# A change to a kernel

A Trainium2 kernel in raw Bass. Each change is traced through the code before it is run; then its result is given, and at the end why.

## The inputs

The reference program's inputs, by name, type and shape:

~~~text
x: float32 [100000, 32]
src: int32 [25000]
dst: int32 [25000]
edge_type_86: int32 [25000]
L1_gnn_theta: float32 [5]
L2_gnn_weight: float32 [16, 32, 32]
L2_gnn_w_comp: float32 [86, 16]
L2_gnn_self_loop_weight: float32 [32, 32]
L2_gnn_A1_w: float32 [32, 32]
L2_gnn_A1_b: float32 [32]
L2_gnn_A2_w: float32 [32, 32]
L2_gnn_A2_b: float32 [32]
L2_gnn_rel_emb: float32 [86, 32]
~~~

## The kernel

This version passes the check below. Parts that the changes do not touch are left out, as marked.

~~~python
import concourse.bass as bass
from concourse import mybir
from contextlib import ExitStack
import math
N = 100000
E = 25000
D = 32
NREL, NBAS = 86, 16
L1_STEPS, L3_STEPS = 4, 10
ALPHA = 0.1
EPS = 1e-5
P = 128
EC = -(-E // P)
EW = EC * D
NCOL = -(-N // P)
NPAD = P * NCOL
PADNODE = NPAD - 1
FAR = 1.0e6
MAGIC = 12582912.0
PAYLOAD = D + 1
SC = 256
UC = 512
HALF = 50048
APART = 256
SPAD, DPAD = -14000, 115000
DROWS_U = P * EC // UC
DSKIP = P * SC - P * EC
LATE_KEY = 30000
W = 64
GW1, GW = 64, 60
SPLIT = 32768.0
W2S = {"l1": 14, "l3": 12}
W2 = max(W2S.values())
W3 = 4
ROWW = D + 1
OWNW = D + 5
X2W = D + 1
LAST_ROWS = E - (P - 1) * EC
DCH = 39
DCHUNKS = 20
DROWS = DCH * DCHUNKS
TAIL_P, TAIL_C = 32, 5
assert P * DROWS + TAIL_P * TAIL_C == N
L2_PARTS = ((0, 100), (100, EC))
XS_PARTS = ((0, 140), (140, 180), (180, EC))
OWN_PARTS = ((0, 180), (180, EC))
L2_TURNS = ((0, 24), (24, EC // 4))
FREE_ROWS, ROWS_PACE = 24, 1.25
FREE_SENDS, SENDS_BESIDE = 40, 150
FILLS_LISTING, FILLS_PLACING = 20, 16
AHEAD = 13
SORT_PACE = (("sorting", "merging", 3), ("merging", "resorting", 2), ("resorting", "sorted", 3))
LIST_LINKS = 3
FEED = 40
FEEDS = tuple((k, min(k + FEED, EC)) for k in range(0, EC, FEED))
UNROLL = 4
TURNS = DCHUNKS // UNROLL
EARLY = 2
def build(nc, x, src, dst, etype, theta, w_basis, w_comp, w_self, a1t, a1b, a2t, a2b, rel, out):
    f32, f16, i32 = mybir.dt.float32, mybir.dt.float16, mybir.dt.int32
    ALU, ACT, AX = mybir.AluOpType, mybir.ActivationFunctionType, mybir.AxisListType
    V, S, T, G = nc.vector, nc.scalar, nc.tensor, nc.gpsimd
    sorted_dram = nc.dram_tensor("sorted_keys", (P * SC, 1), f32, kind="Internal").ap()
    words_dram = [nc.dram_tensor(f"group_words{k}", (2 * P * SC, 1), i32, kind="Internal").ap() for k in range(2)]
    back_dram = nc.dram_tensor("source_ends", (P * SC, 1), f32, kind="Internal").ap()
    pay_dram = nc.dram_tensor("payload_by_dst", (P * EC, PAYLOAD), f32, kind="Internal").ap()
    u1_dram = nc.dram_tensor("l1_rows", (P * EC, D), f32, kind="Internal").ap()
    x2_dram = nc.dram_tensor("x2_rows", (P * EC, X2W), f32, kind="Internal").ap()
    u3_dram = nc.dram_tensor("l3_rows", (P * EC, D), f32, kind="Internal").ap()
    tables = {}
    for lay in ("l1", "l3"):
        for name, n, w in (("own", P * EC, OWNW), ("first", P * EC, ROWW), ("own_listed", P * W, OWNW),
                           ("second", P * W, ROWW), ("third", P * W2S[lay], D)):
            tables[lay, name] = nc.dram_tensor(f"{lay}_{name}_rows", (n, w), f32, kind="Internal").ap()
    links_dram = nc.dram_tensor("l3_link_rows", (P * W2S["l3"], ROWW), f32, kind="Internal").ap()
    ctx = ExitStack()
    with ctx:
        def sb(name, cols, dt=f32, parts=P):
            return ctx.enter_context(nc.sbuf_tensor(name, [parts, cols], dt))
        def sem(name):
            return ctx.enter_context(nc.semaphore(name))
        pay = sb("pay", EC * OWNW)
        mf = sb("mf", 2 * EW + 4 * D)
# ... lines 84 to 87 left out
        def rows(ap):
            return ap.rearrange("p (c f) -> p c f", f=D)
        PAY = pay[:, 0:EC * PAYLOAD].rearrange("p (c w) -> p c w", w=PAYLOAD)
        M_f, F_f = mf[:, 0:EW], mf[:, EW:2 * EW]
        M, F = rows(M_f), rows(F_f)
        XY = mf[:].rearrange("p (c w) -> p c w", w=2 * D)
        XDW = xd_t[:].rearrange("p (c w) -> p c w", w=X2W)
        X2T = z_t[:].rearrange("p (c w) -> p c w", w=X2W)
        XD, XS, Z, OUT = XDW[:, :, 0:D], rows(xs_t[:]), rows(z_t[:, 0:EW]), rows(out_t[:])
        U_f = pay[:, 0:EW]
        U = rows(U_f)
# ... lines 99 to 101 left out
        def col(n):
            return c[n][:, 0:EC]
# ... lines 104 to 145 left out
        RC = NBAS + 3 * D
# ... lines 147 to 155 left out
        def at(a, n, dt=f32):
            return mf[:, a:a + n] if dt == f32 else mf[:, a:a + n].bitcast(dt)
        UA, UB, UT = (at(k * UC, UC) for k in range(3))
# ... lines 159 to 165 left out
        SCR = [at(s_at + k * UC, UC) for k in range(8)]
        SCRI = [at(s_at + k * UC, UC, i32) for k in range(8)]
        pat_at = s_at + 8 * UC
        PAT = [at(pat_at + k * SC, SC) for k in range(8)]
        SORTED = at(pat_at + 8 * SC, SC)
        assert pat_at + 9 * SC <= 2 * EW + 4 * D
        w_at = 3 * UC
        WS1, WS2, WD1, WD2 = (at(w_at + k * EC, EC, i32) for k in range(4))
        WX = at(w_at + 4 * EC, SC, i32)
        BACK = at(w_at + 4 * EC + SC, EC, i32)
        BACKF = at(w_at + 4 * EC + SC, EC)
        DW = DCH * D
        def chunks(tile):
            return [tile[:, b * DW:(b + 1) * DW] for b in range(4)]
        dense_x = [chunks(z_t), chunks(z_t), chunks(out_t)]
        def dense_temps(wide, narrow):
            return ([[wide[:, (2 * k + b) * DW:(2 * k + b + 1) * DW] for b in range(2)] for k in range(2)]
                    + [[narrow[:, (2 * k + b) * DCH:(2 * k + b + 1) * DCH] for b in range(2)] for k in range(3)])
        EARLY_IN, LATE_IN, MIDDLE_IN = range(3)
# ... lines 185 to 187 left out
        OWNT = ownt_f.rearrange("p (c w) -> p c w", w=OWNW)
        first_f = mf[:, 0:EC * ROWW]
        FIRST = first_f.rearrange("p (c w) -> p c w", w=ROWW)
# ... lines 191 to 199 left out
        kept_keys = kept[:, k2:k3].rearrange("p (q w) -> p q w", w=ROWW)[:, :, D]
        assert EC * ROWW + kept_w <= 2 * EW + 4 * D and EW + P <= EC * X2W
        Zc, Tc = (rows(pay[:, k * CW:(k + 1) * CW]) for k in range(2))
        second_f = mf[:, 0:W * ROWW]
        SECOND = second_f.rearrange("p (q w) -> p q w", w=ROWW)
# ... lines 205 to 212 left out
        LINK = link_f.rearrange("p (q w) -> p q w", w=ROWW)
        v_at += W2 * ROWW
        got_f = z_t[:, v_at:v_at + W3 * ROWW]
        GOT = got_f.rearrange("p (q w) -> p q w", w=ROWW)
        v_at += W3 * ROWW
        V3, V3T = (rows(z_t[:, v_at + k * W3 * D:v_at + (k + 1) * W3 * D]) for k in range(2))
        x4c_at = 4 * DW
        assert x4c_at <= EC * OWNW and v_at + 2 * W3 * D <= EW
        def placing(tile, w, wo, nv):
            hot = tile[:, 0:w * P // 2].bitcast(f16).rearrange("p (q j) -> p q j", j=P)
            given = tile[:, w * P // 2:w * P // 2 + w * wo * nv].bitcast(f16).rearrange("p (q c d) -> p q c d", c=wo, d=2 * nv)
            assert w * P // 2 + w * wo * nv <= EW
            return hot, given
        place_eq = Tc.rearrange("p c f -> p (c f)").bitcast(f16)
# ... lines 227 to 249 left out
        rxy_high, rxy_low = (w16[:, o7 + (2 + k) * RC:o7 + (3 + k) * RC] for k in range(2))
        assert o6 + NBAS * D + 2 * RC <= x4c_at
        sprod = rows(pay[:, o5:o5 + 4 * D])
        psum = ctx.enter_context(nc.psum_tensor("psum", [P, 4096], f32))
        ps = [psum[:, 1024 * k:1024 * k + 1024] for k in range(4)]
        MEAN, SCALE = ps[3][:, 0:EC], ps[3][:, EC:2 * EC]
        FED = [psum[:, 1536 * b:1536 * b + FEED * D] for b in range(2)]
# ... lines 257 to 260 left out
        MISC = ps[3][:, 768:768 + P]
        CAR = ps[3][:, 768 + P:768 + P + D]
        PLACED = ps[0][:, 0:4 * W2]
        PAIRS = ps[1][:, 0:W3 * P]
        TURNED = ps[2][:, 0:W3 * D]
# ... lines 266 to 269 left out
        SEMS = """padded weights_in pool_filled pool_consts dve_setup dve
# ... lines 271 to 276 left out
            u1_ready u1_stored m1_in l1_chain s2_ready s2_stored s_final
            x2src_in0 x2src_in1 x2dst_in0 x2dst_in1 l2_oh l2_xin l2_xy l2_tr l2_tc l2_mm l2_cs l2_prod l2_done l2_sprod l2_scored gate_in gate_out
            list_in list_out fits1_set fits_set listed_in listed_out
            l1_zero l1_own_ready l1_own_stored l1_own_in l1_first_ready l1_first_stored l1_first_in
# ... lines 281 to 291 left out
            def __init__(self, eng, sm, base=0, loop=None, per=0):
                self.eng, self.sm, self.n, self.base, self.loop, self.per = eng, sm, 0, base, loop, per
            def at(self, n):
                v = self.base + n
                return v if self.loop is None else self.loop * self.per + v
            def __call__(self, ins):
                self.n += 1
                ins.then_inc(self.sm, 1)
                self.eng.wait_ge(self.sm, self.at(self.n))
            def many(self, inss):
                self.n += 1
                inss[-1].then_inc(self.sm, 1)
                self.eng.wait_ge(self.sm, self.at(self.n))
        def bc(ap, n=D):
            return ap.unsqueeze(2).to_broadcast([ap.shape[0], ap.shape[1], n])
        def bf(ap, n=EC):
            return ap.unsqueeze(1).to_broadcast([ap.shape[0], n, ap.shape[1]])
        @block.sync
        def _(sp):
            sp.wait_ge(s["padded"], 1)
            full = P - 16
            def by_rows(tile, arr, landed):
                sp.dma_start(tile[0:full, 0:EC], arr[0:full * EC].rearrange("(p c) -> p c", c=EC)).then_inc(landed, 16)
                sp.dma_start(tile[full:P - 1, 0:EC],
                             arr[full * EC:(P - 1) * EC].rearrange("(p c) -> p c", c=EC)).then_inc(landed, 16)
                sp.dma_start(tile[P - 1:P, 0:LAST_ROWS],
                             arr[(P - 1) * EC:E].rearrange("(p c) -> p c", p=1)).then_inc(landed, 16)
# ... lines 319 to 340 left out
            def flat(dram, first, count, parts):
                return dram[first:first + count].rearrange("(p c) w -> p (c w)", p=parts)
# ... lines 343 to 361 left out
            def listed_tables(lay, parts):
                for k, (lo, hi) in enumerate(parts):
                    sp.wait_ge(s[lay + "_own_ready"], k + 1)
                    sp.dma_start(tables[lay, "own"].rearrange("(p c) w -> p c w", p=P)[:, lo:hi, :],
                                 OWNT[:, lo:hi, :]).then_inc(s[lay + "_own_stored"], 16)
                sp.wait_ge(s[lay + "_first_ready"], 1)
                sp.dma_start(tables[lay, "first"].rearrange("(p c) w -> p (c w)", p=P), first_f).then_inc(s[lay + "_first_stored"], 16)
            def later_tables(lay):
                sp.wait_ge(s[lay + "_second_ready"], 1)
                sp.dma_start(tables[lay, "second"].rearrange("(p c) w -> p (c w)", p=P), second_f).then_inc(s[lay + "_second_stored"], 16)
                sp.wait_ge(s[lay + "_listed_ready"], 1)
                sp.dma_start(tables[lay, "own_listed"].rearrange("(p c) w -> p (c w)", p=P), own1_f).then_inc(s[lay + "_listed_stored"], 16)
# ... lines 374 to 404 left out
            with sp.Else():
                with sp.Fori(0, L3_STEPS) as i:
                    sp.wait_ge(s["u3_ready"], i + 1)
                    sp.dma_start(u3_dram.rearrange("(p c) w -> p (c w)", p=P), U_f).then_inc(s["u3_stored"], 16)
        marks = {}
        @block.vector
        def _(dve):
            link = Chain(dve, s["dve"])
            marks.clear()
            def tt(o, a, b, op):
                return V.tensor_tensor(o, a, b, op)
            def ts(o, a, s1, s2, op0, op1=None):
                return V.tensor_scalar(o, a, s1, s2, op0, op1) if op1 is not None else V.tensor_scalar(o, a, s1, None, op0)
            def roots(sin, sout):
                count = [0]
                def root(chain, o, a, w=EC):
                    count[0] += 1
                    V.tensor_copy(c["sq_in"][:, 0:w], a).then_inc(s[sin], 1)
                    dve.wait_ge(s[sout], count[0])
                    chain(V.reciprocal(o, c["sq_out"][:, 0:w]))
                return root
# ... lines 426 to 443 left out
            def with_fed(step):
                for k, (lo, hi) in enumerate(FEEDS):
                    dve.wait_ge(s["fed"], feeds[0] + 1)
                    feeds[0] += 1
                    step(lo, hi, rows(FED[k % 2][:, 0:(hi - lo) * D])).then_inc(s["fed_used"], 1)
                dve.wait_ge(s["fed_used"], feeds[0])
            def scaled_by(out, a, column):
                link(V.tensor_copy(MEAN, column))
                return tt(out, a, bc(MEAN), ALU.mult)
            def layernorm_of(xin, hout, tmp, chain, root, w=EC):
                m, v = c["st1"][:, 0:w], c["st2"][:, 0:w]
                chain(V.tensor_reduce(m, xin, AX.X, ALU.add))
                chain(ts(m, m, 1.0 / D, None, ALU.mult))
                chain(tt(tmp, xin, bc(m), ALU.subtract))
                chain(tt(hout, tmp, tmp, ALU.mult))
                chain(V.tensor_reduce(v, hout, AX.X, ALU.add))
                chain(ts(v, v, 1.0 / D, EPS, ALU.mult, ALU.add))
                root(chain, m, v, w)
                chain(V.scalar_tensor_tensor(out=hout, in0=tmp, scalar=0.0, in1=bc(m), op0=ALU.max, op1=ALU.mult))
            def root(o, a):
                root_main(link, o, a)
# ... lines 465 to 498 left out
            def pairs(a, d):
                v = a.rearrange("p (n two d) -> p n two d", two=2, d=d)
                return v[:, :, 0, :], v[:, :, 1, :]
            def swap_parts(out, a, dist):
                for k in range(0, P, 2 * dist):
                    link(V.tensor_copy(out[k:k + dist], a[k + dist:k + 2 * dist]))
                    link(V.tensor_copy(out[k + dist:k + 2 * dist], a[k:k + dist]))
            def exchange_parts(o, a, other, dist, mask=None):
                swap_parts(other, a, dist)
                todo = []
                for k in range(0, P, 2 * dist):
                    lo, hi = slice(k, k + dist), slice(k + dist, k + 2 * dist)
                    todo.append(tt(o[lo], a[lo], other[lo], ALU.min))
                    todo.append(tt(o[hi], a[hi], other[hi], ALU.max))
                    if mask is not None:
                        todo.append(tt(mask[lo], a[lo], other[lo], ALU.is_gt))
                        todo.append(tt(mask[hi], other[hi], a[hi], ALU.is_gt))
                link.many(todo)
            def exchange(o, a, d, mask=None):
                (alo, ahi), (olo, ohi) = pairs(a, d), pairs(o, d)
                todo = [tt(olo, alo, ahi, ALU.min), tt(ohi, alo, ahi, ALU.max)]
                if mask is not None:
                    todo.append(tt(mask.rearrange("p (n d) -> p n d", d=d), alo, ahi, ALU.is_gt))
                link.many(todo)
            def merge_level(bufs, other, top, masks=None):
# ... lines 524 to 528 left out
                if top >= first:
                    link(V.transpose(bufs[1], bufs[0]))
                    bufs.reverse()
                    for j in range(min(top, first + 4), first - 1, -1):
                        exchange(bufs[1], bufs[0], 2 ** (j - first), m(j))
                        bufs.reverse()
                    link(V.transpose(bufs[1], bufs[0]))
                    bufs.reverse()
                for j in range(min(top, first - 1), -1, -1):
                    exchange(bufs[1], bufs[0], 2 ** j, m(j))
                    bufs.reverse()
            def sort_rows(first):
# ... lines 541 to 543 left out
                for level in range(1, 16):
                    merge_level(bufs, other, level - 1)
                    a = bufs[0]
                    if level <= 6:
                        link(tt(a, a, PAT[level], ALU.mult))
                    elif level == 7:
                        link(V.scalar_tensor_tensor(out=a, in0=a, scalar=psign[:, 0:1], in1=PAT[7], op0=ALU.mult, op1=ALU.mult))
                    elif level <= 13:
                        link(ts(a, a, psign[:, level - 1:level], None, ALU.mult))
                    elif level == 14:
                        link(ts(a, a, psign[:, 6:7], None, ALU.mult))
                return bufs[0]
# ... lines 556 to 633 left out
            for end, count, out in ((runS, leftS_, UA), (runD, leftD, UB)):
                oi, ci = out.bitcast(i32), isS.bitcast(i32)
                link(ts(oi, end, float(P * EC - 1), None, ALU.min))
                link(ts(oi, oi, 15, None, ALU.logical_shift_left))
                link(V.tensor_copy(ci, count))
# ... lines 639 to 657 left out
            def words_turned():
                for k in range(2):
                    link(V.transpose(temps2[k].bitcast(f32), words[k].bitcast(f32)))
                    words[k], temps2[k] = temps2[k], words[k]
# ... lines 662 to 673 left out
            def split(word, end, count):
                link(ts(inti, word, 15, None, ALU.logical_shift_right))
                if end is not None:
                    link(V.tensor_copy(end, inti))
                link(ts(inti, word, 32767, None, ALU.bitwise_and))
                link(V.tensor_copy(count, inti))
# ... lines 680 to 689 left out
            link(V.scalar_tensor_tensor(out=icols["outD"][:], in0=col("tmp"), scalar=FAR, in1=col("tmp2"), op0=ALU.mult, op1=ALU.add))
            marks["resorting"] = link.n
            sortedi = SORTED.bitcast(i32)
            ends, place = SCRI[1][:, 0:SC], SCR[5][:, 0:SC]
            link(ts(ends, sortedi, 32767, None, ALU.bitwise_and))
            link(V.tensor_copy(SCR[6][:, 0:SC], ends))
            dve.wait_ge(s["low_ready"], 1)
            link(ts(place, SCR[6][:, 0:SC], float(APART - 1 - (APART + LATE_KEY)), None, ALU.add))
# ... lines 698 to 704 left out
            dve.wait_ge(s["words_x_in"], 16)
            link(ts(ends, WX, 15, None, ALU.logical_shift_right))
            last, lasti = place, SCRI[5][:, 0:SC]
            link(V.tensor_copy(last, ends))
            link(V.scalar_tensor_tensor(out=last, in0=where[:, 0:SC], scalar=back_row, in1=last, op0=ALU.add, op1=ALU.is_equal))
            link(tt(last, last, late, ALU.mult))
            link(ts(lasti, last, 32768.0, None, ALU.mult))
            link(tt(ends, ends, lasti, ALU.bitwise_or))
            dve.wait_ge(s["words_stored"], 32)
            link(tt(UA.bitcast(i32)[:, 0:SC], backi, ends, ALU.bitwise_or))
            V.tensor_copy(SORTED, sort_rows(UA[:, 0:SC])).then_inc(s["back_ready"], 1)
            dve.wait_ge(s["back_in"], 16)
# ... lines 717 to 732 left out
            root(col("dis"), col("cont"))
            marks["sorted"] = link.n
            dve.wait_ge(s["xdst_in"], 16 * EC)
            U3 = rows(pay[:, 0:EW])
# ... lines 737 to 746 left out
            def dense_pair(slots, pn, cn, chain, number, place=EARLY_IN):
# ... lines 748 to 750 left out
                X = [dense_x[place][sl][0:pn, 0:w] for sl in slots]
# ... lines 752 to 783 left out
            PER = 2 * 2 * (3 * 5 + 2 + 2)
            def turn_half(i, h, chain, place):
                dve.wait_ge(s[f"dense_in{h}"], 32 * i + 32)
                dense_pair([2 * h, 2 * h + 1], P, DCH, chain, lambda l, b: 12 * i + (3 + 6 * h + 2 * l + b + 1), place)
            def dense_turns(first, last, place):
                with dve.Fori(first, last) as i:
                    ch = Chain(dve, s["dense_chain"], tail_chain.n, i, PER)
                    for h in range(2):
                        turn_half(i, h, ch, place)
                    assert ch.n == PER, ch.n
                dve.wait_ge(s["dense_done"], UNROLL * last + 1)
            dense_turns(0, EARLY, EARLY_IN)
            seg = [0]
            def segments():
                seg[0] += 1
                kn = col("kn")
                link(V.memset(c["cont"][:], 0.0))
                link(tt(c["cont"][:, 1:EC], kn[:, 1:EC], kn[:, 0:EC - 1], ALU.is_equal))
                link(ts(col("head"), kn, kn[:, 0:1], None, ALU.is_equal))
                V.tensor_copy(small[:, 0:1], kn[:, 0:1]).then_inc(s["keys_in"], 1)
                dve.wait_ge(s["keys_out"], seg[0])
                link(V.scalar_tensor_tensor(out=wcarry[:], in0=MISC, scalar=kn[:, EC - 1:EC], in1=upper[:],
                                            op0=ALU.is_equal, op1=ALU.mult))
            def segment_sums(chain, m, ins, outs, number, tmp):
                chain.many([V.tensor_tensor_scan(Z[:, :, f], col("cont"), m[:, :, f], 0.0, ALU.mult, ALU.add)
                            for f in range(D)])
                V.tensor_copy(last_row, Z[:, EC - 1, :]).then_inc(ins, 1)
                dve.wait_ge(outs, number)
                chain(tt(tmp, bf(CAR), bc(col("head")), ALU.mult))
                chain(tt(Z, Z, tmp, ALU.add))
            listed = [0]
            def ask(column):
                listed[0] += 1
                V.tensor_copy(small[:, 3:4], column).then_inc(s["list_in"], 1)
                dve.wait_ge(s["list_out"], listed[0])
# ... lines 819 to 884 left out
            def ranked(act, w, wo):
                place = c["sq_in"][:, 0:w]
                link(V.tensor_tensor_scan(place, act, act, 0.0, ALU.add, ALU.max))
                ask(place[:, w - 1:w])
                link(V.tensor_reduce(small[:, 1:2], MISC, AX.X, ALU.add))
                link(ts(small[:, 1:2], small[:, 1:2], P * wo + 0.5, float(EC), ALU.is_gt, ALU.mult))
                link(tt(most_listed[:], most_listed[:], small[:, 1:2], ALU.max))
                link(V.tensor_copy(small[:, 0:1], CAR[:, 0:1]))
                link(V.scalar_tensor_tensor(out=place, in0=place, scalar=small[:, 0:1], in1=act, op0=ALU.add, op1=ALU.mult))
                return place
            def spread(place, act, values, w, wo, tile):
                nv = len(values)
                hot, given = placing(tile, w, wo, nv)
                part, line = c["st1"][:, 0:w], c["st2"][:, 0:w]
                cells = place_eq[:, 0:w * wo].rearrange("p (q c) -> p q c", c=wo)
                d_at = 2 * W * W2
# ... lines 901 to 908 left out
                link(V.tensor_copy(digits[:, nv:2 * nv, :], digiti))
                link(ts(part, place, 1.0 / wo, -0.5 / wo - 0.5, ALU.mult, ALU.add))
                link(ts(part, part, MAGIC, None, ALU.add))
                link(ts(part, part, MAGIC, None, ALU.subtract))
                link(V.scalar_tensor_tensor(out=line, in0=part, scalar=-float(wo), in1=place, op0=ALU.mult, op1=ALU.add))
                link(tt(cells, iota_p[:, 1:wo + 1].unsqueeze(1).to_broadcast([P, w, wo]), bc(line, wo), ALU.is_equal))
                link.many([tt(hot, iota_p[:].unsqueeze(1).to_broadcast([P, w, P]), bc(part, P), ALU.is_equal)]
                          + [tt(given[:, :, :, d], cells, bc(digits[:, d, :], wo), ALU.mult) for d in range(2 * nv)])
                V.memset(small[:, 2:3], 0.0).then_inc(s["place_in"], 1)
            def gathered_up(out, wo, nv):
                placed[0] += 1
                dve.wait_ge(s["place_out"], placed[0])
                both = c["tmp"][:, 0:2 * nv * wo]
                link(V.tensor_copy(both, PLACED[:, 0:2 * nv * wo]))
                both = both.rearrange("p (c d) -> p c d", d=2 * nv)
                link(V.scalar_tensor_tensor(out=out, in0=both[:, :, 0:nv], scalar=128.0, in1=both[:, :, nv:2 * nv],
                                            op0=ALU.mult, op1=ALU.add))
# ... lines 926 to 959 left out
            def sums_of(chain, w, m, z, cont, carry_in, number):
                chain.many([V.tensor_tensor_scan(z[:, :, f], cont, m[:, :, f], 0.0, ALU.mult, ALU.add) for f in range(D)])
                V.tensor_copy(last_row, z[:, w - 1, :]).then_inc(s[carry_in], 1)
                dve.wait_ge(s[carry_in], number)
# ... lines 964 to 966 left out
            V.memset(kept_keys, FAR).then_inc(s["l1_zero"], 1)
            def source_norm(part):
                lo, hi = XS_PARTS[part]
                dve.wait_ge(s[f"xsrc_in{part}"], 16 * (hi - lo))
                layernorm(XS[:, lo:hi, :], M[:, lo:hi, :], OUT[:, lo:hi, :], w=hi - lo)
            source_norm(0)
            marks["listing"] = link.n
            dve.wait_ge(s["payload_in"], 16 * EC)
            link(V.tensor_copy(icols["l1"][:], PAY[:, :, D]))
            compact_edges(PAY[:, :, D], col("send"), wt)
            segment_sums(link, PAY[:, :, 0:D], s["carry_in"], s["carry_out"], 1, OUT)
            marks["summed"] = link.n
            link(V.tensor_copy(OWNT[:, :, D], col("l3S")))
            link(V.tensor_copy(OWNT[:, :, D + 1], col("dis")))
# ... lines 981 to 983 left out
            def first_layer(lo, hi):
                xs, z, o, norm = XS[:, lo:hi, :], Z[:, lo:hi, :], OUT[:, lo:hi, :], bc(col("nsrc")[:, lo:hi], D)
                link(tt(o, M[:, lo:hi, :], norm, ALU.mult))
                link(tt(z, z, o, ALU.add))
                link(tt(z, z, norm, ALU.mult))
                link(tt(xs, xs, z, ALU.add))
                V.tensor_copy(OWNT[:, lo:hi, 0:D], xs).then_inc(s["l1_own_ready"], 1)
# ... lines 991 to 1035 left out
            with dve.If(longest <= GW1):
# ... lines 1037 to 1053 left out
                def l1_step(i, m):
                    ch = Chain(dve, s["l1c_chain"], base_n + i * PER2)
                    sums_of(ch, w2, m, z2, cn2, "l1c_carry_in", i + 1)
                    dve.wait_ge(s["l1c_carry_out"], i + 1)
                    ch(tt(t2, bf(CAR, w2), bc(hd2), ALU.mult))
                    ch(tt(z2, z2, t2, ALU.add))
                    ch(tt(z2, z2, bc(ds2), ALU.mult))
                    if i < L1_STEPS - 2:
                        tt(u2, z2, bc(ds2), ALU.mult).then_inc(s["l1_third_ready"], 1)
                    ch(V.scalar_tensor_tensor(out=O2, in0=z2, scalar=cf[i + 1], in1=O2, op0=ALU.mult, op1=ALU.add))
                    assert ch.n == PER2
                l1_step(0, m2)
                for i in range(1, L1_STEPS - 1):
# ... lines 1067 to 1076 left out
            with dve.Else():
                ch = Chain(dve, s["l1_chain"])
                rootf = roots("root1f_in", "root1f_out")
                dve.wait_ge(s["s2_stored"], 16)
                dve.wait_ge(s["dense_out"], 16 * (UNROLL * (EARLY + 1) + 1))
                layernorm_of(XS, F, Z, ch, rootf)
                ch(V.memset(M_f, 0.0))
                ch(tt(U, F, bc(col("dis")), ALU.mult))
                V.tensor_copy(small[:, 2:3], small[:, 3:4]).then_inc(s["u1_ready"], 1)
                ch(ts(OUT, F, theta_sb[:, 0:1], None, ALU.mult))
                base = ch.n
                PER1 = 1 + 2 + 4
                with dve.Fori(0, L1_STEPS) as i:
                    chl = Chain(dve, s["l1_chain"], base, i, PER1)
                    dve.wait_ge(s["m1_in"], 16 * EC * i + 16 * EC)
                    segment_sums(chl, M, s["carry1_in"], s["carry1_out"], i + 1, U)
                    chl(tt(Z, Z, bc(col("dis")), ALU.mult))
                    chl(tt(F, F, Z, ALU.subtract))
                    chl(tt(U, F, bc(col("dis")), ALU.mult))
                    V.tensor_copy(small[:, 2:3], small[:, 3:4]).then_inc(s["u1_ready"], 1)
                    chl(V.scalar_tensor_tensor(out=OUT, in0=F, scalar=theta_sb[:, bass.ds(i + 1, 1)], in1=OUT,
                                               op0=ALU.mult, op1=ALU.add))
                    assert chl.n == PER1
                ch = Chain(dve, s["l1_chain"], base + L1_STEPS * PER1)
                ch(tt(XS, XS, OUT, ALU.add))
                ch(V.tensor_copy(x2, XS))
                V.tensor_copy(X2T[:, :, D], col("l3S")).then_inc(s["s2_ready"], 1)
                V.memset(small[:, 1:2], 0.0).then_inc(s["s_final"], 1)
                dve.wait_ge(s["u1_stored"], 16 * L1_STEPS)
                dve.wait_ge(s["s2_stored"], 32)
                dve.wait_ge(s["s2_ready"], 2)
                dve.wait_ge(s["s_final"], 1)
                V.memset(small[:, 2:3], 0.0).then_inc(s["dense_go"], 1)
                dense_turns(EARLY + 1, TURNS, LATE_IN)
            link(V.tensor_copy(col("kn"), icols["dst"][:]))
            segments()
            root(col("dis"), col("dcnt"))
            link(V.tensor_copy(col("dst_out"), icols["outD"][:]))
            for part, (lo, hi) in enumerate(L2_PARTS):
                dve.wait_ge(s[f"x2src_in{part}"], 16 * (hi - lo))
            link(V.tensor_copy(col("kn"), XY[:, 0:EC, D]))
            link(V.tensor_copy(icols["l3"][:], col("kn")))
            link(V.memset(XY[:, EC:EC + 2, :], 0.0))
            compact_edges(col("kn"), col("own"), wt)
            dve.wait_ge(s["dense_out"], 16 * (DCHUNKS + 1))
            dve.wait_ge(s["s2_stored"], 16)
            def halves_of(high, low, whole):
                link(V.tensor_copy(high, whole))
                link(tt(low, whole, high, ALU.subtract))
            by_output = w_sb[:].rearrange("p (b o) -> p o b", o=D)
            halves_of(w_high.rearrange("p (o b) -> p o b", b=NBAS), w_low.rearrange("p (o b) -> p o b", b=NBAS), by_output)
            halves_of(rw_high, rw_low, rw_sb[:])
            halves_of(rxy_high, rxy_low, rxy_sb[:])
            def l2_inputs(part):
                lo, hi = L2_PARTS[part]
                w = hi - lo
                xy, xy16, z, xd = XY[:, lo:hi, :], XY16[:, lo:hi, :], Z[:, lo:hi, :], XD[:, lo:hi, :]
                dve.wait_ge(s[f"x2src_in{part}"], 16 * w)
                link(ts(col("tmp")[:, lo:hi], xy[:, :, D], FAR / 2, FAR, ALU.is_lt, ALU.mult))
                link(V.tensor_copy(col("tmp2")[:, lo:hi], icols["outS"][:, lo:hi]))
                link(tt(icols["outS"][:, lo:hi], col("tmp")[:, lo:hi], col("tmp2")[:, lo:hi], ALU.add))
                layernorm(xy[:, :, 0:D], xy[:, :, D:2 * D], z, w=w)
                V.scalar_tensor_tensor(out=OUT[:, lo:hi, :], in0=xy[:, :, D:2 * D], scalar=ALPHA, in1=xy[:, :, 0:D],
                                       op0=ALU.mult, op1=ALU.add).then_inc(s["outs_ready"], 1)
                dve.wait_ge(s["outs_ready"], part + 1)
                halves_of(xy16[:, :, 0:D], xy16[:, :, D:2 * D], xy[:, :, D:2 * D])
                dve.wait_ge(s[f"x2dst_in{part}"], 16 * w)
                layernorm(xd, z, xy[:, :, D:2 * D], w=w)
                halves_of(xy16[:, :, 2 * D:3 * D], xy16[:, :, 3 * D:4 * D], z)
                V.tensor_copy(small[:, 2:3], small[:, 3:4]).then_inc(s["l2_xin"], 1)
            l2_inputs(0)
            types = iota_r.unsqueeze(1).to_broadcast([P, 4, NREL])
            def build_types(first, half):
                tt(oh4[half], types, bc(c["et"][:, first], NREL), ALU.is_equal).then_inc(s["l2_oh"], 1)
            CUR = XS
            V.memset(sums[:, 7:8], 0.0).then_inc(s["l2_prod"], 2)
            V.memset(sums[:, 6:7], 0.0).then_inc(s["l2_scored"], 1)
            V.memset(sums[:, 5:6], 0.0).then_inc(s["l2_done"], 2)
            build_types(slice(0, 4), 0)
            build_types(slice(4, 8), 1)
            def add_bases(t, slot):
                dve.wait_ge(s["l2_prod"], t + 3)
                V.tensor_reduce(Z[:, bass.ds(t, 1), :], prod[slot].rearrange("p (o b) -> p o b", b=NBAS).unsqueeze(1),
                                AX.X, ALU.add).then_inc(s["l2_done"], 1)
            def l2_turn(i, half, more=True):
                for b in range(4):
                    t = 4 * i + b
                    dve.wait_ge(s["l2_cs"], t + 1)
                    if b == 3:
                        dve.wait_ge(s["l2_scored"], i + 1)
                        tt(sprod, cs4[:, :, NBAS:NBAS + D], cs4[:, :, NBAS + D:NBAS + 2 * D], ALU.mult).then_inc(s["l2_sprod"], 1)
                    dve.wait_ge(s["l2_done"], t + 1)
                    tt(prod[b % 2].rearrange("p (o b) -> p o b", b=NBAS), PWm[b % 2].rearrange("p (o b) -> p o b", b=NBAS),
                       cs[b][:, 0:NBAS].unsqueeze(1).to_broadcast([P, D, NBAS]), ALU.mult).then_inc(s["l2_prod"], 1)
# ... lines 1171 to 1178 left out
            def l2_turns(first, last):
                with dve.Fori(first // 2, last // 2) as i:
                    for half in range(2):
                        l2_turn(2 * i + half, half)
                if last % 2:
                    l2_turn(last - 1, 0, False)
            l2_turns(*L2_TURNS[0])
            l2_inputs(1)
            l2_turns(*L2_TURNS[1])
            dve.wait_ge(s["l2_scored"], EC // 4 + 1)
            dve.wait_ge(s["l2_done"], EC + 2)
            ts(col("score"), col("score"), float(D) ** -0.5, 0.0, ALU.mult, ALU.max).then_inc(s["gate_in"], 1)
            dve.wait_ge(s["gate_out"], 1)
# ... lines 1192 to 1228 left out
            dve.wait_ge(s["l3_first_in"], 16 * GW)
            marks["listing3"] = link.n
            sums_of(link, W, M1, Zc, contc, "listed_in", 2)
            dve.wait_ge(s["listed_out"], 2)
# ... lines 1233 to 1236 left out
            V.memset(small[:, 2:3], 0.0).then_inc(s["l3_second_ready"], 1)
            marks["listed3"] = link.n
            link(ts(valid1, SECOND[:, :, D], FAR / 2, FAR, ALU.is_lt, ALU.mult))
            link(tt(nohome, nohome, valid1, ALU.add))
# ... lines 1241 to 1297 left out
            with dve.Else():
# ... lines 1299 to 1311 left out
                with dve.Fori(0, L3_STEPS) as i:
# ... lines 1313 to 1318 left out
                    V.tensor_copy(small[:, 2:3], small[:, 3:4]).then_inc(s["u3_ready"], 1)
                    assert ch.n == PER3
                tt(XD, XD, Z, ALU.add).then_inc(s["d_final"], 1)
        @block.gpsimd
        def _(pool):
            def gather(dest, table, idx, bound, sm, n=EC, first=0):
                for k in range(first, first + n):
                    G.indirect_dma_start(out=dest(k), out_offset=None, in_=table,
                                         in_offset=bass.IndirectOffsetOnAxis(ap=idx[:, k:k + 1], axis=0),
                                         bounds_check=bound, oob_is_err=False).then_inc(sm, 16)
            def scatter(table, source, idx, bound, sm, n=EC, first=0):
                for k in range(first, first + n):
                    G.indirect_dma_start(out=table, out_offset=bass.IndirectOffsetOnAxis(ap=idx[:, k:k + 1], axis=0),
                                         in_=source(k), in_offset=None,
                                         bounds_check=bound, oob_is_err=False).then_inc(sm, 16)
# ... lines 1334 to 1358 left out
            pool.wait_ge(s["dve"], 1)
            pace = [(marks[a], marks[b], n) for a, b, n in SORT_PACE]
            turns = [v for lo, hi, n in pace for v in range(lo + n, hi, n)]
            for k in range(EC):
                if k >= AHEAD:
                    pool.wait_ge(s["dve"], turns[min(k - AHEAD, len(turns) - 1)])
                gather(lambda k: XD[:, k, :], x, icols["dst"], N - 1, s["xdst_in"], 1, k)
            pool.wait_ge(s["srows_idx"], 1)
            def source_rows(part):
                lo, hi = XS_PARTS[part]
                for k in range(lo, hi):
                    if part == 1:
                        pool.wait_ge(s["dve"], min(marks["listing"] + LIST_LINKS * (k - lo), marks["summed"]))
                    gather(lambda k: XS[:, k, :], x, icols["srcS"], N - 1, s[f"xsrc_in{part}"], 1, k)
            source_rows(0)
            pool.wait_ge(s["pay_stored"], 16)
# ... lines 1375 to 1379 left out
            gather(lambda k: OWN1[:, k, :], tables["l1", "own"], owni, P * EC - 1, s["l1_own_in"], GW1)
            pool.wait_ge(s["l1_first_stored"], 16)
            gather(lambda k: M1[:, k, :], tables["l1", "first"], pf0, P * EC - 1, s["l1_first_in"], GW1)
            pool.wait_ge(s["fits1_set"], 1)
            longest = pool.value_load(fits[0:1, 0:1], min_val=0, max_val=EC)
            with pool.If(longest <= GW1):
                w2 = W2S["l1"]
                pool.wait_ge(s["l1_second_stored"], 16)
                gather(lambda k: M2[:, k, :], tables["l1", "second"], pf2, P * W - 1, s["l1_second_in"], w2)
                pool.wait_ge(s["l1_listed_stored"], 16)
                gather(lambda k: OWN2[:, k, :], tables["l1", "own_listed"], own2i, P * W - 1, s["l1_listed_in"], w2)
                pool.wait_ge(s["s2_stored"], 16)
                share = GW1 // 2
                for k in range(2):
                    pool.wait_ge(s["l1_third_stored"], 16 * k + 16)
                    gather(lambda q: M3[:, q, :], tables["l1", "third"], pf3, P * w2 - 1, s["l1_third_in"], w2)
                    scatter(x2_dram, lambda q: OWN1[:, q, 0:X2W], homei, P * EC - 1, s["x2c_out"], share, share * k)
                pool.wait_ge(s["x2c2_ready"], 1)
                scatter(x2_dram, lambda q: OWN2[:, q, 0:X2W], home2i, P * EC - 1, s["x2c_out"], w2)
                pool.wait_ge(s["x2c_out"], 16 * (GW1 + w2))
            with pool.Else():
                with pool.Fori(0, L1_STEPS) as i:
                    pool.wait_ge(s["u1_stored"], 16 * i + 16)
                    pool.wait_ge(s["turn1"], i + 1)
                    G.tensor_tensor(idle[:, 0:1], idle[:, 1:2], idle[:, 1:2], ALU.add).then_inc(s["turn1"], 1)
                    gather(lambda k: M[:, k, :], u1_dram, icols["l1"], P * EC - 1, s["m1_in"])
                pool.wait_ge(s["s2_stored"], 32)
            pool.wait_ge(s["s_final"], 1)
            for part, (lo, hi) in enumerate(L2_PARTS):
                gather(lambda k: XY[:, k, 0:X2W], x2_dram, icols["srcX"], P * EC - 1, s[f"x2src_in{part}"], hi - lo, lo)
            tiles_before = 4 * L2_TURNS[1][0]
            for part, (lo, hi) in enumerate(L2_PARTS):
                for k in range(lo, hi):
                    if part == 1 and k >= lo + FREE_ROWS:
                        pool.wait_ge(s["l2_done"], 2 + int((k - lo - FREE_ROWS) * ROWS_PACE))
                    gather(lambda k: XDW[:, k, :], x2_dram, icols["dstX"], P * EC - 1, s[f"x2dst_in{part}"], 1, k)
            assert (L2_PARTS[1][1] - L2_PARTS[1][0] - FREE_ROWS) * ROWS_PACE < tiles_before
            pool.wait_ge(s["dense_out"], 16 * (DCHUNKS + 1))
            for part, (lo, hi) in enumerate(L2_PARTS):
                pool.wait_ge(s["outs_ready"], part + 1)
                for k in range(lo, hi):
                    if FREE_SENDS <= k < SENDS_BESIDE:
                        pool.wait_ge(s["l2_done"], 2 + tiles_before + (k - FREE_SENDS) * 10 // 11)
                    scatter(out, lambda q: OUT[:, q, :], icols["outS"], N - 1, s["outs_scattered"], 1, k)
            pool.wait_ge(s["l3_zero"], 1)
            pool.wait_ge(s["l3_own_stored"], 16)
            gather(lambda k: OWN1[:, k, :], tables["l3", "own"], owni, P * EC - 1, s["l3_own_in"], GW)
            pool.wait_ge(s["l3_first_stored"], 16)
            gather(lambda k: M1[:, k, :], tables["l3", "first"], pf0, P * EC - 1, s["l3_first_in"], GW)
            w2 = W2S["l3"]
            def fills(first, n):
                scatter(out, lambda q: OUT[:, q, :], icols["outF"], N - 1, s["dfull_out"], n, first)
            pool.wait_ge(s["d_rows_ready"], 1)
            for k in range(FILLS_LISTING):
                pool.wait_ge(s["dve"], min(marks["listing3"] + 2 * k + 2, marks["listed3"]))
                fills(k, 1)
            pool.wait_ge(s["l3_second_stored"], 16)
            gather(lambda k: M2[:, k, :], tables["l3", "second"], pf2, P * W - 1, s["l3_second_in"], w2)
            pool.wait_ge(s["l3_listed_stored"], 16)
            gather(lambda k: OWN2[:, k, :], tables["l3", "own_listed"], own2i, P * W - 1, s["l3_listed_in"], w2)
            early = FILLS_LISTING + FILLS_PLACING
            fills(FILLS_LISTING, FILLS_PLACING)
            pool.wait_ge(s["fits_set"], 1)
            longest = pool.value_load(fits[0:1, 1:2], min_val=0, max_val=EC)
            with pool.If(longest <= GW):
                pool.wait_ge(s["l3_third_stored"], 16)
                gather(lambda q: GOT[:, q, :], links_dram, from3, P * w2 - 1, s["l3_third_in"], W3)
                for k in range(L3_STEPS - 2):
                    pool.wait_ge(s["link_turn_in"], k + 1)
                    if k < L3_STEPS - 3:
                        fills(early + 4 * k, 4)
                early += 4 * (L3_STEPS - 3)
                pool.wait_ge(s["l3_back_clear"], 16)
                scatter(tables["l3", "third"], lambda q: V3[:, q, :], slot3, P * w2 - 1, s["l3_back_out"], W3)
                fills(early, EC - early)
                scatter(out, lambda q: OWN1[:, q, 0:D], homei, N - 1, s["dc_out"], GW)
# ... lines 1456 to 1471 left out
        def _(act):
            roots = [0]
            def root(n):
                for _ in range(n):
                    roots[0] += 1
                    act.wait_ge(s["root_in"], roots[0])
                    S.activation(col("sq_out"), col("sq_in"), ACT.Sqrt).then_inc(s["root_out"], 1)
            norms, feeds = [0], [0]
            def norm(tmp, hout, w=EC):
                for k, side in enumerate((slice(0, w // 2), slice(w // 2, w))):
                    act.wait_ge(s["norm_centred"], 2 * norms[0] + k + 1)
                    S.activation(hout[:, side, :], tmp[:, side, :], ACT.Square).then_inc(s["norm_squared"], 1)
                root(1)
                norms[0] += 1
            def feed(source):
                act.wait_ge(s["normed"], norms[0])
                for k, (lo, hi) in enumerate(FEEDS):
                    if feeds[0] > 1:
                        act.wait_ge(s["fed_used"], feeds[0] - 1)
                    S.copy(rows(FED[k % 2][:, 0:(hi - lo) * D]), source[:, lo:hi, :]).then_inc(s["fed"], 1)
                    feeds[0] += 1
# ... lines 1493 to 1503 left out
            def dense_act(nb, pn, cn, number, place=EARLY_IN):
                w = cn * D
                dxc, dsq, dst1, dst2, dst3 = temps[place]
                for l in range(3):
                    for b in range(nb):
                        act.wait_ge(s["dense_xc"], number(l, b))
                        S.activation(dsq[b][0:pn, 0:w], dxc[b][0:pn, 0:w], ACT.Square).then_inc(s["dense_sq"], 1)
                    for b in range(nb):
                        act.wait_ge(s["dense_var"], number(l, b))
                        S.activation(dst3[b][0:pn, 0:cn], dst2[b][0:pn, 0:cn], ACT.Sqrt).then_inc(s["dense_root"], 1)
# ... lines 1514 to 1520 left out
            def dense_turn(i, last, place):
                dx = dense_x[place]
                for h in range(2):
                    if not (last and h == 1):
                        act.wait_ge(s["dense_out"], 64 * i + 16 * (1 + 2 * h))
                        for b in range(2):
# ... lines 1527 to 1534 left out
            def dense_turns(first, last, place):
                dx = dense_x[place]
                for b in range(2):
                    o = (UNROLL * first + b) * DW
                    act.dma_start(dx[b], xflat[:, o:o + DW]).then_inc(s["dense_in0"], 16)
                if last - 1 > first:
                    with act.Fori(first, last - 1) as i:
                        dense_turn(i, False, place)
                dense_turn(last - 1, True, place)
# ... lines 1544 to 1546 left out
            def branch_roots(sin, sout, widths, before=0):
                for k, w in enumerate(widths, before):
                    act.wait_ge(s[sin], k + 1)
                    S.activation(c["sq_out"][:, 0:w], c["sq_in"][:, 0:w], ACT.Sqrt).then_inc(s[sout], 1)
# ... lines 1551 to 1560 left out
            with act.Else():
                branch_roots("root1f_in", "root1f_out", [EC])
                act.wait_ge(s["dense_go"], 3)
                dense_turns(EARLY + 1, TURNS, LATE_IN)
            def norm_l2_inputs(part):
                lo, hi = L2_PARTS[part]
                norm(Z[:, lo:hi, :], XY[:, lo:hi, D:2 * D], hi - lo)
                norm(XY[:, lo:hi, D:2 * D], Z[:, lo:hi, :], hi - lo)
# ... lines 1569 to 1571 left out
            def take_rows(first, half, n=4):
                S.copy(xyc4[half][:, 0:n, :], XY16[:, first, :]).then_inc(s["l2_xy"], 1)
            take_rows(slice(0, 4), 0)
            def turned(t, b):
                act.wait_ge(s["l2_tr"], t + 2)
                S.copy(xyt[b], XYTp[b % 2])
                S.copy(oht[b], OTp[b % 2]).then_inc(s["l2_tc"], 1)
            turned(0, 0)
            def l2_turn(i, half, ahead=4):
                for b in range(4):
                    t = 4 * i + b
                    if b == 0:
                        act.wait_ge(s["l2_tr"], t + 1)
                        take_rows(bass.ds(t + 4, ahead), 1 - half, ahead)
                    turned(t + 1, (b + 1) % 4)
                    act.wait_ge(s["l2_mm"], t + 1)
                    S.copy(XS[:, bass.ds(t, 1), :], PSm[b % 2][:, RC - D:RC].unsqueeze(1))
                    if b == 0:
                        act.wait_ge(s["l2_scored"], i + 1)
                    S.copy(cs[b][:, 0:RC - D], PSm[b % 2][:, 0:RC - D]).then_inc(s["l2_cs"], 1)
            def l2_turns(first, last):
                with act.Fori(first // 2, last // 2) as i:
                    for half in range(2):
                        l2_turn(2 * i + half, half)
                if last % 2:
                    l2_turn(last - 1, 0, 2)
            l2_turns(*L2_TURNS[0])
            norm_l2_inputs(1)
            act.wait_ge(s["l2_xin"], 2)
            l2_turns(*L2_TURNS[1])
            act.wait_ge(s["gate_in"], 1)
            S.activation(col("sq_out"), col("score"), ACT.Tanh).then_inc(s["gate_out"], 1)
# ... lines 1604 to 1623 left out
            def first_keys(k):
                pe.wait_ge(s["keys_in"], k)
                T.matmul(MISC, small[:, 0:1].to_broadcast([P, P]), ident[:], start=True, stop=True).then_inc(s["keys_out"], 1)
            def carry(ins, outs, number):
                pe.wait_ge(ins, number)
                T.matmul(CAR, wcarry[:], last_row, start=True, stop=True).then_inc(outs, 1)
            def compact_list(before, matrix, turned):
                pe.wait_ge(s["list_in"], before + 1)
                T.matmul(MISC, small[:, 3:4].to_broadcast([P, P]), ident[:], start=True, stop=True).then_inc(s["list_out"], 1)
                pe.wait_ge(s["list_in"], before + 2)
                T.transpose(MISC, matrix, ident[:]).then_inc(s["list_out"], 1)
                pe.wait_ge(s["list_in"], before + 3)
                T.matmul(MISC, small[:, 3:4].to_broadcast([P, P]), ident[:], start=True, stop=True).then_inc(s["list_out"], 1)
                pe.wait_ge(s["list_in"], before + 4)
                T.matmul(MISC[:, 0:1], turned, small[:, 3:4], start=True, stop=True).then_inc(s["list_out"], 1)
            def place(number, tile, w, wo, nv):
                hot, given = placing(tile, w, wo, nv)
                pe.wait_ge(s["place_in"], number)
                for q in range(w):
                    ins = T.matmul(PLACED[:, 0:2 * nv * wo], hot[:, q, :], given[:, q, :, :].rearrange("p c d -> p (c d)"),
                                   start=q == 0, stop=q == w - 1)
                ins.then_inc(s["place_out"], 1)
            def rank_list(before):
                pe.wait_ge(s["list_in"], before + 1)
                T.matmul(CAR[:, 0:1], upper[:], small[:, 3:4], start=True, stop=True)
                T.matmul(MISC, small[:, 3:4].to_broadcast([P, P]), ident[:], start=True, stop=True).then_inc(s["list_out"], 1)
            def place_listed(before, number, lay, tile):
                rank_list(before)
                place(number, tile, W, W2S[lay], 2)
                pe.wait_ge(s["list_in"], before + 2)
                T.transpose(MISC, wc[:], ident[:]).then_inc(s["list_out"], 1)
                for k in (3, 4):
                    pe.wait_ge(s["list_in"], before + k)
                    T.matmul(MISC, small[:, 3:4].to_broadcast([P, P]), ident[:], start=True, stop=True).then_inc(s["list_out"], 1)
            def listed_carry(number):
                pe.wait_ge(s["listed_in"], number)
                T.matmul(CAR, wc[:], last_row, start=True, stop=True).then_inc(s["listed_out"], 1)
# ... lines 1661 to 1676 left out
            def turn_tile(turn, b, ahead=1):
                if b % 4 == 0:
                    pe.wait_ge(s["l2_oh"], turn + 1)
                    pe.wait_ge(s["l2_xy"], turn + 1)
                T.transpose(OTp[b % 2], oh[b], ident16[:])
                T.transpose(XYTp[b % 2], xyc[b], ident16[:]).then_inc(s["l2_tr"], ahead)
            def l2_turn(i, half):
                for b in range(4):
                    t = 4 * i + b
                    turn_tile(i + 1 if b == 3 else i, (4 * half + b + 1) % 8)
                    pe.wait_ge(s["l2_tc"], t + 1)
                    pe.wait_ge(s["l2_prod"], t + 1)
                    T.matmul(PWm[b % 2], xyt[b][0:2 * D, :], w_high, start=True, stop=False)
                    T.matmul(PWm[b % 2], xyt[b][0:2 * D, :], w_low, start=False, stop=True)
                    T.matmul(PSm[b % 2], oht[b], rw_high, start=True, stop=False)
                    T.matmul(PSm[b % 2], oht[b], rw_low, start=False, stop=False)
                    T.matmul(PSm[b % 2], xyt[b], rxy_high, start=False, stop=False)
                    T.matmul(PSm[b % 2], xyt[b], rxy_low, start=False, stop=True).then_inc(s["l2_mm"], 1)
# ... lines 1695 to 1711 left out
                def last_sums(number):
                    pe.wait_ge(s["lc_carry_in"], number)
                    T.matmul(CAR, wc2, last_row, start=True, stop=True).then_inc(s["lc_carry_out"], 1)
# ... lines 1715 to 1726 left out
def kernel(x, src, dst, edge_type_86, L1_gnn_theta, L2_gnn_weight, L2_gnn_w_comp, L2_gnn_self_loop_weight,
# ... lines 1728 to 1739 left out
    for name, a in given.items():
        a = np.ascontiguousarray(a)
        arrays["in_" + name] = a
        args[name] = nc.dram_tensor("in_" + name, a.shape, mybir.dt.from_np(a.dtype), kind="ExternalInput").ap()
    args["out"] = nc.dram_tensor("out_0", (N, D), mybir.dt.float32, kind="ExternalOutput").ap()
# ... lines 1745 to 1748 left out
~~~

## The check

Each version is built for the chip and then run in the instruction-level simulator with its race detector on. The run must end, and the outputs must be finite and agree with the reference within bounds. A version can fail by a data race, a semaphore race, a deadlock, NaN or inf, wrong values, a read of memory that it has not written, or a refusal by the build. The simulator fills memory that was never written with NaN and refuses most reads of bytes that still belong to an earlier tile.

## Change 1, to the kernel above

~~~diff
--- before.py
+++ after.py
@@ -41,12 +41,12 @@
 DROWS = DCH * DCHUNKS
 TAIL_P, TAIL_C = 32, 5
 assert P * DROWS + TAIL_P * TAIL_C == N
-L2_PARTS = ((0, 100), (100, EC))
+L2_PARTS = ((0, 72), (72, EC))
 XS_PARTS = ((0, 140), (140, 180), (180, EC))
 OWN_PARTS = ((0, 180), (180, EC))
-L2_TURNS = ((0, 24), (24, EC // 4))
-FREE_ROWS, ROWS_PACE = 24, 1.25
-FREE_SENDS, SENDS_BESIDE = 40, 150
+L2_TURNS = ((0, 18), (18, EC // 4))
+FREE_ROWS, ROWS_BESIDE, ROW_LINKS = 12, 66, 2
+SENDS_BESIDE = 140
 FILLS_LISTING, FILLS_PLACING = 20, 16
 AHEAD = 13
 SORT_PACE = (("sorting", "merging", 3), ("merging", "resorting", 2), ("resorting", "sorted", 3))
@@ -1108,6 +1108,7 @@
                 dve.wait_ge(s["s_final"], 1)
                 V.memset(small[:, 2:3], 0.0).then_inc(s["dense_go"], 1)
                 dense_turns(EARLY + 1, TURNS, LATE_IN)
+            marks["ends"] = link.n
             link(V.tensor_copy(col("kn"), icols["dst"][:]))
             segments()
             root(col("dis"), col("dcnt"))
@@ -1118,6 +1119,7 @@
             link(V.tensor_copy(icols["l3"][:], col("kn")))
             link(V.memset(XY[:, EC:EC + 2, :], 0.0))
             compact_edges(col("kn"), col("own"), wt)
+            marks["ended"] = link.n
             dve.wait_ge(s["dense_out"], 16 * (DCHUNKS + 1))
             dve.wait_ge(s["s2_stored"], 16)
             def halves_of(high, low, whole):
@@ -1410,16 +1412,18 @@
             tiles_before = 4 * L2_TURNS[1][0]
             for part, (lo, hi) in enumerate(L2_PARTS):
                 for k in range(lo, hi):
-                    if part == 1 and k >= lo + FREE_ROWS:
-                        pool.wait_ge(s["l2_done"], 2 + int((k - lo - FREE_ROWS) * ROWS_PACE))
+                    if part == 0:
+                        pool.wait_ge(s["dve"], min(marks["ends"] + ROW_LINKS * (k + 1), marks["ended"]))
+                    elif FREE_ROWS <= k - lo < FREE_ROWS + ROWS_BESIDE:
+                        pool.wait_ge(s["l2_done"], 2 + k - lo - FREE_ROWS)
                     gather(lambda k: XDW[:, k, :], x2_dram, icols["dstX"], P * EC - 1, s[f"x2dst_in{part}"], 1, k)
-            assert (L2_PARTS[1][1] - L2_PARTS[1][0] - FREE_ROWS) * ROWS_PACE < tiles_before
+            assert ROWS_BESIDE < tiles_before
             pool.wait_ge(s["dense_out"], 16 * (DCHUNKS + 1))
             for part, (lo, hi) in enumerate(L2_PARTS):
                 pool.wait_ge(s["outs_ready"], part + 1)
                 for k in range(lo, hi):
-                    if FREE_SENDS <= k < SENDS_BESIDE:
-                        pool.wait_ge(s["l2_done"], 2 + tiles_before + (k - FREE_SENDS) * 10 // 11)
+                    if k < SENDS_BESIDE:
+                        pool.wait_ge(s["l2_done"], 2 + tiles_before + k * 10 // 11)
                     scatter(out, lambda q: OUT[:, q, :], icols["outS"], N - 1, s["outs_scattered"], 1, k)
             pool.wait_ge(s["l3_zero"], 1)
             pool.wait_ge(s["l3_own_stored"], 16)
~~~

### Trace

1. The diff, hunk by hunk.
 - Constants: `L2_PARTS` splits at 72 instead of 100. `L2_TURNS` splits at 18 instead of 24. The row and send pacing constants change.
 - Vector: `marks["ends"]` and `marks["ended"]` record `link.n` around the edge-list work. No instruction is added.
 - Pool, destination rows: part 0 is paced on `s["dve"]`, and part 1 on `s["l2_done"]` for rows 12 to 77 of the part, into `XDW`.
 - Pool, sends from `OUT`: every `k < 140` now waits on `l2_done`.

2. Sizes. EC = ceil(25000/128) = 196, so there are 49 turns of four tiles. `tiles_before` = 4·18 = 72. `l2_turns(0,18)` is `Fori(0, 9)` with no odd tail. `l2_turns(18,49)` is `Fori(9, 24)` covering turns 18 to 47, then turn 48 through the `last % 2` branch. Every tile is covered once. Half parity holds, since 18 is even.

3. Can part 0's new wait on `dve` block? `marks` is filled while the vector block is built, ahead of the pool block, which already uses other marks. The wait is `min(marks["ends"] + 2*(k+1), marks["ended"])`. Between the marks the vector engine waits for `x2src_in0` and `x2src_in1`, whose gathers the pool issues before this loop. The part sizes 72 and 124 match `16 * (hi - lo)` on both sides. The vector wait for `x2dst_in0` stands in `l2_inputs(0)`, after `ended`. Part of `compact_edges` is left out, but it runs on the vector side with PE replies, and no printed line makes it wait for these destination rows. No cycle appears.

4. Part 1 rows: `FREE_ROWS <= k - lo < 78` waits on `2 + k - lo - 12`, at most 2 + 65 = 67. Tiles 0 to 71 can bring `l2_done` up to 74 before `l2_inputs(1)` needs `x2dst_in1`. `add_bases` lags by some tiles (lines 1171 to 1178 are left out), but a margin of seven remains. `assert ROWS_BESIDE < tiles_before` is 66 < 72. This part holds.

5. Which XY rows do the early turns read? Vector prepares rows 0 to 71 in `l2_inputs(0)`, runs `l2_turns(*L2_TURNS[0])`, and only then runs `l2_inputs(1)` for rows 72 to 195. ScalarE, however, works one turn ahead: `take_rows(bass.ds(t + 4, ahead), 1 - half, ahead)`.
 - Turn 0: rows 4 to 7, prepared.
 - Turn 9: rows 40 to 43, prepared.
 - Turn 17, the last: t = 68, so rows 72 to 75. These belong to part 1 and are not prepared.
 In the old split, turn 23 took rows 96 to 99, inside the part ending at 100. The four spare rows of the old 100 against 96 were this look-ahead. The new 72 against 72 has none.

6. Does a wait stop that read? ScalarE's `act.wait_ge(s["l2_xin"], 2)` comes after `l2_turns(*L2_TURNS[0])` and after `norm_l2_inputs(1)`. In turn 17 the only wait before `take_rows` is `l2_tr >= t + 1`. PE even needs this copy: `turn_tile(i + 1 if b == 3 else i, ...)` with i = 17 waits for `l2_xy >= 19`. So the read happens before preparation on every schedule.

7. Is it a race with the vector's later writes? Vector enters `l2_inputs(1)` only after `l2_cs >= 72`. That increment follows `l2_mm >= 72`, which PE issues after waiting for `l2_xy >= 19`, incremented by this very copy. The read is therefore ordered before the writes. On the earlier side, vector waits for all `x2src_in` before its `l2_xin`. The order is fixed, so this is stale data and not a race.

8. What are those bytes? `halves_of(xy16[:, :, 0:D], xy16[:, :, D:2 * D], ...)` and the later `halves_of(xy16[:, :, 2 * D:3 * D], xy16[:, :, 3 * D:4 * D], z)` put four blocks of D values in each row, and `XY` rows are 2D fp32 wide, which fits an fp16 view of the same row (its definition is left out). `OUT` is formed from `xy` just before the halves overwrite it, in keeping with that view. At turn 17 the rows hold raw fp32 from `XY[:, k, 0:X2W]`, plus whatever the upper columns held. Read as fp16, the low 16 bits of a computed fp32 value are essentially arbitrary, and one in 32 such patterns has the all-ones exponent, which is inf or NaN. Four rows on 128 partitions give 128·4·32 = 16384 low halves from gathered columns. About 500 non-finite values are to be expected even before the leftover columns.

9. Do they get used? Turn 17, b = 3 transposes tile 72 from this copy, and `turned(72, 0)` copies it to `xyt[0]`. Turn 18 multiplies `xyt[b]` by `w_high` and `rxy_high`, writes `XS[:, bass.ds(t, 1), :]`, and feeds the products. Turn 18's own `take_rows` takes rows 76 onward, so rows 72 to 75 are never taken again. Even if every value were finite, four columns would be wrong.

10. Sends: do the `l2_done` targets exist? The memset adds 2 and each of the 196 tiles adds 1, giving 198, in agreement with `dve.wait_ge(s["l2_done"], EC + 2)`. New targets `2 + 72 + k * 10 // 11`:
 - k = 0: 74.
 - k = 72: 74 + 65 = 139.
 - k = 137: 74 + 124 = 198.
 - k = 138: 74 + 125 = 199.
 - k = 139: 74 + 126 = 200.
 The old last target was 98 + 109·10//11 = 98 + 99 = 197. The last two new targets exceed 198, so no printed increment meets them. The pool would stop at k = 138 and never reach `pool.wait_ge(s["l3_zero"], 1)` or the third layer's gathers, on which vector later waits. That is a second fault, a hang, though lines 1171 to 1178 are unseen.

11. Which is met first? The raw-bit read happens at turn 17, and its values enter matmuls at turn 18. The pool's impossible wait is reached only after all 196 tiles are done. The check counts NaN or inf on the way, so the non-finite values come more than a hundred tiles earlier. The hang would be the result if non-finite intermediates were let through to the end. Wrong finite values come third, as that needs every bit pattern to be harmless. The forecast is failure by NaN or inf, with deadlock as the close second.

Verdict before the run: it produces NaN or inf (chance of passing: 2 in 100).

### Result

The version produced NaN or inf.

~~~text
NonfiniteError: mf has 754 nan elements, 1.1505126953125%
~~~

## Trying a fix

Steps 5 and 8 found it: the 754 nan elements at 1.1505126953125% mean 65536 elements read from `mf`, which is 128 partitions × 4 rows × 128 fp16, one `take_rows`. The first part needs four look-ahead rows. Step 10's targets of 199 and 200 need mending too.

~~~diff
--- before.py
+++ after.py
@@ -42,10 +42,10 @@
 TAIL_P, TAIL_C = 32, 5
 assert P * DROWS + TAIL_P * TAIL_C == N
-L2_PARTS = ((0, 72), (72, EC))
+L2_PARTS = ((0, 76), (76, EC))
 XS_PARTS = ((0, 140), (140, 180), (180, EC))
 OWN_PARTS = ((0, 180), (180, EC))
 L2_TURNS = ((0, 18), (18, EC // 4))
 FREE_ROWS, ROWS_BESIDE, ROW_LINKS = 12, 66, 2
-SENDS_BESIDE = 140
+SENDS_BESIDE = 138
 FILLS_LISTING, FILLS_PLACING = 20, 16
 AHEAD = 13
~~~

Turn 17 now takes rows 72 to 75 from the prepared part, with the same four spare rows as before the change. Part 1 keeps 120 rows, so its paced rows 12 to 77 still fit. The last paced send, k = 137, waits for 198, which the vector engine also awaits. The remaining risk is an ordering in left-out lines that the new pacing disturbs; it looks small. Chance of passing: 86 in 100.

The patched version passed the check.

The run confirms that the two lines together pass the check; it was not made on a chip. The wider first part cures the fault: turn 17 now reads prepared rows, with no added wait. `SENDS_BESIDE = 138` was not tested alone, so the hang it removes rests on the printed counts. It gives up only the pacing of sends 138 and 139.

## Why change 1 failed

The rule comes from the code: with 18 early turns of four tiles and a look-ahead of four, the first part needs r ≥ 4·18 + 4 = 76 rows. The original had 100 ≥ 4·24 + 4. A chip would be harmed too, since tile 72 is multiplied from a copy that is never taken again. For the sends, the largest `l2_done` target must not exceed the total of its increments.

The trace in hindsight. Step 5 decided it, by running the last early turn with numbers; steps 6 and 7, which show the order fixed, hold. The message bears out step 8's reading of the fp16 view, which had rested on a left-out definition: the count of elements read is four rows of 4·D values on every partition.

The hang of step 10 was never reached in a run, and lines 1171 to 1178 are unseen. In the patched version the last paced send, k = 137, waits for 74 + 1370 // 11 = 198, which by the printed counts is the exact total and leaves no slack.

To carry over. When moving a split between prepared rows and the loop turns that use them, run the last turn before the split and add its look-ahead rows. When a pacing limit changes, compare the largest wait target with the total of the increments that can come without the waiting engine's later work, as step 4 does for the rows of part 1.
